# A change to a kernel

A Trainium2 kernel in raw Bass for eight cores. Each change is traced through the code before it is run; then its result is given, and at the end why.

## The inputs

From the reference program:

~~~python
kernel_name = 'mk_recurrent_d1_jaxref_1024_81da50'
def setup_inputs(seed: int = 0):
    np.random.seed(seed)
    _w = jnp.asarray
    def _L0_attn_setup():
        import jax, jax.numpy as jnp
        import numpy as np
        N_HEAD = 16
        LATENT = 32
        def _rotate_half(x):
            xe = x[..., ::2]
            xo = x[..., 1::2]
            return jnp.stack((-xo, xe), axis=-1).reshape(x.shape)
        def _rope_tables(T, latent_dim, dtype):
            inv_freq = 1.0 / 10000.0 ** (jnp.arange(0, latent_dim, 2, dtype=jnp.float32) / latent_dim)
            t = jnp.arange(T, dtype=jnp.float32)
            freqs = jnp.outer(t, inv_freq)
            cos = jnp.repeat(jnp.cos(freqs), 2, axis=-1)[:, :latent_dim]
            sin = jnp.repeat(jnp.sin(freqs), 2, axis=-1)[:, :latent_dim]
            return (cos.astype(dtype), sin.astype(dtype))
        key = jax.random.key(seed)
        ks = jax.random.split(key, 14)
        C = 1024
        hd = C // N_HEAD
        L = LATENT
        s = 0.02
        return {'x': jax.random.normal(ks[0], (4, 2048, C), jnp.float32), 'c_attn_w': jax.random.normal(ks[1], (3 * C, C), jnp.float32) * s, 'c_attn_b': jnp.zeros((3 * C,), jnp.float32), 'q2l_w': jax.random.normal(ks[2], (L, hd), jnp.float32) * s, 'q2l_b': jnp.zeros((L,), jnp.float32), 'kv2l_w': jax.random.normal(ks[3], (L, hd), jnp.float32) * s, 'kv2l_b': jnp.zeros((L,), jnp.float32), 'l2o_w': jax.random.normal(ks[4], (hd, L), jnp.float32) * s, 'l2o_b': jnp.zeros((hd,), jnp.float32), 'wqk_w': jax.random.normal(ks[5], (L, L), jnp.float32) * s, 'wqk_b': jnp.zeros((L,), jnp.float32), 'cproj_w': jax.random.normal(ks[6], (C, C), jnp.float32) * s, 'cproj_b': jnp.zeros((C,), jnp.float32)}
    _L0_attn_in = _L0_attn_setup()
    def _L0_ffn_setup():
        import jax, jax.numpy as jnp
        import numpy as np
        DIM = 1024
        HIDDEN = 3072
        SCALE = 1.0 / 127.0
        def _dequant(w_int, dtype):
            return w_int.astype(dtype) * jnp.asarray(SCALE, dtype)
        key = jax.random.key(seed)
        k_x, k_g, k_u, k_d = jax.random.split(key, 4)
        x = jax.random.normal(k_x, (4, 2048, DIM), dtype=jnp.float32)
        w_gate = jax.random.randint(k_g, (HIDDEN, DIM), -127, 128, dtype=jnp.int32)
        w_up = jax.random.randint(k_u, (HIDDEN, DIM), -127, 128, dtype=jnp.int32)
        w_down = jax.random.randint(k_d, (DIM, HIDDEN), -127, 128, dtype=jnp.int32)
        return {'x': x, 'w_gate': w_gate, 'w_up': w_up, 'w_down': w_down}
    _L0_ffn_in = _L0_ffn_setup()
    _d = {
        "L0_attn_x": _L0_attn_in["x"],
        "L0_attn_c_attn_w": _L0_attn_in["c_attn_w"],
        "L0_attn_c_attn_b": _L0_attn_in["c_attn_b"],
        "L0_attn_q2l_w": _L0_attn_in["q2l_w"],
        "L0_attn_q2l_b": _L0_attn_in["q2l_b"],
        "L0_attn_kv2l_w": _L0_attn_in["kv2l_w"],
        "L0_attn_kv2l_b": _L0_attn_in["kv2l_b"],
        "L0_attn_l2o_w": _L0_attn_in["l2o_w"],
        "L0_attn_l2o_b": _L0_attn_in["l2o_b"],
        "L0_attn_wqk_w": _L0_attn_in["wqk_w"],
        "L0_attn_wqk_b": _L0_attn_in["wqk_b"],
        "L0_attn_cproj_w": _L0_attn_in["cproj_w"],
        "L0_attn_cproj_b": _L0_attn_in["cproj_b"],
        "L0_ffn_w_gate": _L0_ffn_in["w_gate"],
        "L0_ffn_w_up": _L0_ffn_in["w_up"],
        "L0_ffn_w_down": _L0_ffn_in["w_down"],
    }
    _x0 = _d["L0_attn_x"]
    _d["L0_attn_x"] = jax.random.normal(jax.random.fold_in(jax.random.key(seed), 1), (8, 2048, 1024), dtype=_x0.dtype)
    del _x0
    return _d
~~~

## The kernel

This version passes the check below. Parts that the changes do not touch are left out, as marked.

~~~python
import math
import numpy as np
import ml_dtypes
import concourse.bass as bass
import concourse.mybir as mybir
from concourse.bass_utils import run_bass_kernel_spmd
from contextlib import ExitStack
F32 = mybir.dt.float32
BF16 = mybir.dt.bfloat16
I32 = mybir.dt.int32
AF = mybir.ActivationFunctionType
ALU = mybir.AluOpType
AX = mybir.AxisListType
T = 2048
C = 1024
H = 16
HD = 64
L = 32
FF = 3072
NT = T // 128
NCT = C // 128
NHT = FF // 128
S127 = 1.0 / 127.0
SCL = 1.0 / math.sqrt(L)
EPS = 1e-5
NCORES = 8
NEG = -1.0e30
def _rope_tables():
    inv = 1.0 / (10000.0 ** (np.arange(0, L, 2, dtype=np.float64) / L))
    t = np.arange(T, dtype=np.float64)
    fr = np.outer(t, inv)
    cos = np.repeat(np.cos(fr), 2, axis=-1)[:, :L]
    sin = np.repeat(np.sin(fr), 2, axis=-1)[:, :L]
    sins = sin.copy()
    sins[:, 1::2] = -sin[:, 1::2]
    return cos.T.astype(np.float32), sins.T.astype(np.float32)
CB = {}
# ... lines 38 to 42 left out
NCB = _o
CF = {"qb": (0, 1), "kb": (1, 2), "wqkb": (2, 3), "l2ob": (3, 4), "bcp": (4, 12), "eps": (12, 13)}
NCF = 13
CE = {"bq_lo": (0, 128), "bq_hi": (128, 256), "bkv_lo": (256, 384), "bkv_hi": (384, 512),
      "bqkv": (512, 536)}
NCE = 536
def _host_prep(inp):
# ... lines 50 to 60 left out
    def pair(wt):
        m = np.zeros((128, 64), dtype=f)
        m[0:64, 0:32] = wt
        m[64:128, 32:64] = wt
        return m
    bdq = pair(inp["L0_attn_q2l_w"].T)
    bdkv = pair(inp["L0_attn_kv2l_w"].T)
# ... lines 68 to 73 left out
    wqk1 = np.zeros((128, 128), dtype=f)
    wqk2 = np.zeros((128, 128), dtype=f)
    perm = np.zeros((128, 128), dtype=f)
# ... lines 77 to 95 left out
    cf[:, 0] = np.tile(inp["L0_attn_q2l_b"], 4)
    cf[:, 1] = np.tile(inp["L0_attn_kv2l_b"], 4)
    cf[:, 2] = np.tile(inp["L0_attn_wqk_b"], 4)
    cf[:, 3] = np.tile(inp["L0_attn_l2o_b"], 2)
# ... lines 100 to 110 left out
    d["cos"] = np.ascontiguousarray(np.tile(cosT, (4, 1)))
    d["sins"] = np.ascontiguousarray(np.tile(sinsT, (4, 1)))
    return d
_SHARED_SPECS = [
# ... lines 115 to 117 left out
    ("cb", [128, NCB], F32), ("cf", [128, NCF], F32), ("ce", [128, NCE], F32),
    ("cos", [128, T], F32), ("sins", [128, T], F32),
]
UNITS = [(0, 0), (1, 0), (0, 1), (1, 1), (2, 0), (2, 1), (0, 2), (1, 2), (2, 2),
         (3, 0), (3, 1), (3, 2), (0, 3), (1, 3), (2, 3), (3, 3)]
PE0 = ["F0", 0, "F1", 1, 2, 3, "F2", 4, 5, 6, 7, 8, "F3", 9, 10, 11, 12, 13, "V", 14, 15]
ACT0 = ("n0 f0 f1 n1 f2 n2 f3 n3 n4 f4 f5 n5 f6 n6 f7 r0 n7 n8 r1 n9 r2 f8 f9 n10 f10 f11 r3 "
        "n11 n12 r4 r5 n13 r6 n14 r7 f12 f13 f14 f15 n15 r8 r9 r10 r11 r12 f16 f17 f18 f19 f20 "
        "f21 f22 f23 r13 r14").split()
DVE0 = ("s0 s1 s2 s3 s4 s5 d0 s6 d1 s7 s8 d2 s9 d3 s10 d4 s11 d5 s12 d6 s13 d7 s14 d8 s15 "
        "d9 d10 d11 d12 d13 d14 d15").split()
FOLDS = [(kd, 2 * g + a) for g in range(4) for kd in range(2) for a in range(2)
         ] + [(2, p) for p in range(8)]
M_UNITS = [(t, g, c) for t in range(NT) for g in range(4) for c in range(t // 4 + 1)]
X_STEPS = [(g, j, i) for g in range(4) for j in range(4) for i in range(4 * j + 4)]
def x_span(j, i):
    qoff = max(512 * j, 128 * i)
    return qoff, 512 * j + 512 - qoff
def m_width(t, c):
    return 512 if c < t // 4 else 128 * (t % 4 + 1)
def _plan():
    items = []
    size = {"V": 8, "G": 8, "U": 8, "NT": 4, "D": 24, "CF": 2, "BO": 16, "CP": 4}
    plan = []
    first = [("V", tt) for tt in range(NT)]
    for ht in range(NHT):
        for ch in range(4):
            first += [("G", ht, ch), ("U", ht, ch)]
    late = []
# ... lines 147 to 151 left out
    for ch in range(4):
        late += [("CP", d, ch) for d in range(NCT)]
    at = [0]
    def emit(queue, n):
        while n > 0 and queue:
            if at[0] == 0:
                items.append(queue[0])
            m = size[queue[0][0]]
            k = min(n, m - at[0])
            plan.append(("f", len(items) - 1, at[0], at[0] + k))
            n -= k
            at[0] += k
            if at[0] == m:
                queue.pop(0)
                at[0] = 0
    def whole(queue):
        if at[0]:
            emit(queue, size[queue[0][0]] - at[0])
    emit(first, 16)
    plan.append(("R",))
    weight = [4 * m_width(t, c) / 0.96 + 300 for (t, g, c) in M_UNITS]
    per = sum(size[q[0]] for q in first) / sum(weight)
    owed = 0.0
# ... lines 175 to 185 left out
    mm = sum(size[q[0]] if q[0] != "BO" else 4 for q in late if q[0] != "CP" or q[2] < 2)
# ... lines 187 to 206 left out
    return items, plan
ITEMS, PLAN = _plan()
ITEM_NO = {it: k for k, it in enumerate(ITEMS)}
LAST_MM = {"V": 8, "G": 8, "U": 8, "NT": 4, "D": 24, "CF": 2, "BO": 16, "CP": 4}
WEIGHTS = []
for _it in ITEMS:
    if _it[0] in ("G", "U") and _it[2] == 0:
        WEIGHTS.append((_it[0], _it[1]))
    if _it[0] == "D" and _it[2] == 0:
        WEIGHTS += [("D", _it[1], c) for c in range(3)]
    if _it[0] == "CF" and _it[2] == 0:
        WEIGHTS += [("CF", _it[1], a) for a in range(2)]
W_NO = {w: n for n, w in enumerate(WEIGHTS)}
NSLOT = 6
W_DONE = [ITEM_NO[("BO", w[1])] if w[0] == "CF" else ITEM_NO[(w[0], w[1], 3)] for w in WEIGHTS]
def build_nc():
    nc = bass.Bass("TRN2", target_bir_lowering=False)
    dram = {}
    dram["x"] = nc.dram_tensor("x", [T, C], F32, kind="ExternalInput").ap()
    dram["xT"] = nc.dram_tensor("xT", [C, T], F32, kind="ExternalInput").ap()
    for nm, shp, dt in _SHARED_SPECS:
        dram[nm] = nc.dram_tensor(nm, shp, dt, kind="ExternalInput").ap()
    out_h = nc.dram_tensor("out", [C, T], F32, kind="ExternalOutput").ap()
    es = ExitStack()
    with es:
        def alloc(name, shape, dt):
            return es.enter_context(nc.sbuf_tensor(name, shape, dt))
        def sem(name):
            return es.enter_context(nc.semaphore(name))
        cb = alloc("cb_s", [128, NCB], BF16)
        cf = alloc("cf_s", [128, NCF], F32)
        bqk = alloc("bqk", [128, 12], F32)
# ... lines 239 to 244 left out
        qT = alloc("qT", [128, 4 * T], BF16)
        kT = alloc("kT", [128, 4 * T], BF16)
# ... lines 247 to 253 left out
        PS = es.enter_context(nc.psum_tensor("PS", [128, 4096], F32))
        def cst(nm):
            return cb[:, CB[nm][0]:CB[nm][1]]
        def cfc(nm):
            return cf[:, CF[nm][0]:CF[nm][1]]
        def bank(b):
            return PS[:, b * 512:(b + 1) * 512]
# ... lines 261 to 263 left out
        sg = [pT1[:, 0:512], pT1[:, 512:1024]]
        uu = [pT1[:, 1024:1536], pT1[:, 1536:2048]]
        gS = xnT
        off = [0]
        def early(cols, dt):
            o = off[0]
            off[0] += cols * (2 if dt == F32 else 1)
            assert off[0] <= NHT * T, off[0]
            a = hbuf[:, o:off[0]]
            return a.bitcast(F32) if dt == F32 else a
        xst = [early(1024, F32) for _ in range(3)]
        xn = [early(1024, BF16) for _ in range(3)]
        raw = [early(1024, BF16) for _ in range(12)]
        wp = [early(4096, BF16) for _ in range(3)]
        cos_f = early(2048, F32)
        sins_f = early(2048, F32)
# ... lines 280 to 282 left out
        def cec(nm):
            return ce[:, CE[nm][0]:CE[nm][1]]
        hb_f = hbuf[:].bitcast(F32)
        def xt_piece(d, ch):
            return hb_f[:, d * 2048 + ch * 512: d * 2048 + (ch + 1) * 512]
        tmp_f = [hb_f[:, 16384 + b * 512: 16384 + (b + 1) * 512] for b in range(4)]
        def wc(g, d):
            o = g * 1024 + d * 128
            return kT[:, o:o + 128]
        cb_in = sem("cb_in")
        cf_in = sem("cf_in")
        tab_in = sem("tab_in")
        x_in = [sem("x_in%d" % b) for b in range(3)]
        xnT_in = [sem("xnT_in%d" % b) for b in range(3)]
        raw_in = [sem("raw_in%d" % b) for b in range(12)]
        w_in = [sem("w_in%d" % b) for b in range(NSLOT)]
        xt_in = [sem("xt_in%d" % b) for b in range(NCT)]
        out_st = sem("out_st")
# ... lines 301 to 303 left out
        nrm_s = sem("nrm_s")
        bias_mm = sem("bias_mm")
        bias_v = sem("bias_v")
        fold_mm = sem("fold_mm")
        fold_ev = sem("fold_ev")
        qk_mm = sem("qk_mm")
        qk_v = sem("qk_v")
        rope_mm = sem("rope_mm")
        rope_ev = sem("rope_ev")
        full = [sem("full0"), sem("full1")]
        done = [sem("done0"), sem("done1")]
        prod_v = sem("prod_v")
# ... lines 316 to 328 left out
        for (g, j, i) in X_STEPS:
            diag_count.append((diag_count[-1] if diag_count else 0) + (1 if i >= 4 * j else 0))
        def xn_count(tiles, b):
            return 16 * len([t for t in range(tiles) if t % 3 == b])
        def sync_prog(sy):
            sy.dma_start(out=cf[:], in_=dram["cf"]).then_inc(cf_in, 16)
            sy.dma_start(out=ce, in_=dram["ce"]).then_inc(cf_in, 16)
            def transpose(tt):
                sy.wait_ge(nrm_s, tt + 1)
                sy.dma_start_transpose(
                    out=xnT[:].rearrange("p (c t) -> p c t", c=NCT)[:, :, tt * 128:(tt + 1) * 128],
                    in_=xn[tt % 3]).then_inc(xnT_in[tt % 3], 16)
            for tt in range(NT):
                if tt >= 3:
                    transpose(tt - 3)
                sy.dma_start(out=xst[tt % 3], in_=dram["x"][tt * 128:(tt + 1) * 128, :]
                             ).then_inc(x_in[tt % 3], 16)
                if tt == 2:
                    sy.dma_start(out=cos_f, in_=dram["cos"]).then_inc(tab_in, 16)
                    sy.dma_start(out=sins_f, in_=dram["sins"]).then_inc(tab_in, 16)
            for tt in range(NT - 3, NT):
                transpose(tt)
            k = ITEM_NO[("D", 7, 3)]
            sy.wait_ge(full[k % 2], k // 2 + 1)
            sy.wait_ge(full[(k - 1) % 2], (k - 1) // 2 + 1)
            for d in range(NCT):
                sy.dma_start(out=hb_f[:, d * 2048:(d + 1) * 2048],
                             in_=dram["xT"][d * 128:(d + 1) * 128, :]).then_inc(xt_in[d], 16)
            for n in range(32):
                ch, d = n // 8, n % 8
                sy.wait_ge(add_v, n + 1)
                sy.dma_start(out=out_h[d * 128:(d + 1) * 128, ch * 512:(ch + 1) * 512],
                             in_=xt_piece(d, ch)).then_inc(out_st, 16)
            sy.wait_ge(out_st, 32 * 16)
        def gpsimd_prog(po):
            po.dma_start(out=cb[:], in_=dram["cb"]).then_inc(cb_in, 16)
            for n, (kd, p) in enumerate(FOLDS):
                if n >= 12:
                    po.wait_ge(fold_mm, n - 11)
                po.dma_start(out=raw[n % 12], in_=dram["wqkv"][kd * 8 + p]
                             ).then_inc(raw_in[n % 12], 16)
            def weight(n):
                w = WEIGHTS[n]
                if w[0] == "G":
                    src = dram["wg"][w[1]]
                elif w[0] == "U":
                    src = dram["wu"][w[1]]
                elif w[0] == "D":
                    src = dram["wd"][w[1]][:, w[2] * 1024:(w[2] + 1) * 1024]
                else:
                    src = dram["wcp"][2 * w[1] + w[2]]
                po.dma_start(out=slot[n % NSLOT], in_=src).then_inc(w_in[n % NSLOT], 16)
            for n in range(NSLOT):
                weight(n)
            nxt = NSLOT
            for e in PLAN:
                if e[0] == "f" and e[3] == LAST_MM[ITEMS[e[1]][0]]:
                    k = e[1]
                    while nxt < len(WEIGHTS) and W_DONE[nxt - NSLOT] == k:
                        po.wait_ge(full[k % 2], k // 2 + 1)
                        weight(nxt)
                        nxt += 1
                if e[0] == "X":
                    n = e[1]
                    g, j, i = X_STEPS[n]
                    if i >= 4 * j:
                        p3 = pT[n % 2][:].rearrange("p (h q) -> p h q", h=4)[:, :, 0:128]
                        po.wait_ge(x_ev, n + 1)
                        po.affine_select(out=p3, in_=p3, pattern=[[0, 4], [1, 128]],
                                         compare_op=ALU.is_ge, fill=0.0, base=0,
                                         channel_multiplier=-1).then_inc(mask_p, 1)
        def tensor_prog(pe):
            def mm(out, lhsT, rhs, start=True, stop=True):
                return pe.matmul(out, lhsT, rhs, start=start, stop=stop,
                                 skip_group_check=True)
            pe.wait_ge(cf_in, 32)
            bq = cec("bqkv")
            for kd in range(3):
                lo = cec("bq_lo" if kd == 0 else "bkv_lo")
                hi = cec("bq_hi" if kd == 0 else "bkv_hi")
                ev = bq[:, kd * 8:(kd + 1) * 8:2]
                od = bq[:, kd * 8 + 1:(kd + 1) * 8:2]
                mm(bank(4)[:, kd * 4:kd * 4 + 4], lo, ev, True, False)
                ins = mm(bank(4)[:, kd * 4:kd * 4 + 4], hi, od, False, True)
            ins.then_inc(bias_mm, 1)
            pe.wait_ge(cb_in, 16)
            def fold(n):
                kd, p = FOLDS[n]
                b = bank(6 + n % 2)
                pe.wait_ge(raw_in[n % 12], 16 * (n // 12 + 1))
                if n >= 2:
                    pe.wait_ge(fold_ev, n - 1)
                for ct in range(NCT):
                    ins = mm(b[:, ct * 64:(ct + 1) * 64], raw[n % 12][:, ct * 128:(ct + 1) * 128],
                             cst("bdq") if kd == 0 else cst("bdkv"))
                ins.then_inc(fold_mm, 1)
            def qk(u):
                g, ch = UNITS[u]
                pe.wait_ge(fold_ev, 4 * (g + 1))
                for b in range(3):
                    pe.wait_ge(xnT_in[b], xn_count(4 * ch + 4, b))
                if u >= 2:
                    pe.wait_ge(qk_v, 4 * (u - 1))
                for kd in range(2):
                    for ct in range(NCT):
                        ins = mm(bank(2 * (u % 2) + kd),
                                 wp[kd][:, ct * 512 + g * 128: ct * 512 + (g + 1) * 128],
                                 xnT[:, ct * T + ch * 512: ct * T + (ch + 1) * 512],
                                 ct == 0, ct == NCT - 1)
                    ins.then_inc(qk_mm, 1)
            def rope(u):
                qc, qs, kc, ks = rot[u % 2]
                pe.wait_ge(qk_v, 4 * u + 2)
                if u == 0:
                    pe.wait_ge(bias_v, 2)
                if u >= 1:
                    pe.wait_ge(rope_ev, 2 * u - 1)
                mm(bank(4), cst("wqk1"), qc, True, False)
                mm(bank(4), cst("wqk2"), qs, False, True).then_inc(rope_mm, 1)
                pe.wait_ge(qk_v, 4 * u + 4)
                if u >= 1:
                    pe.wait_ge(rope_ev, 2 * u)
                mm(bank(5), cst("ident"), kc, True, False)
                mm(bank(5), cst("perm"), ks, False, True).then_inc(rope_mm, 1)
            for s in PE0:
                if s == "V":
                    for n in range(16, 24):
                        fold(n)
                elif isinstance(s, str):
                    g = int(s[1])
                    for n in range(4 * g, 4 * g + 4):
                        fold(n)
                else:
                    qk(s)
                    if s >= 1:
                        rope(s - 1)
            def item(k, a, b):
                it = ITEMS[k]
                kind = it[0]
                ps = bank(k % 2)
                if a == 0:
                    if k >= 2:
                        pe.wait_ge(done[k % 2], k // 2)
                    else:
                        pe.wait_ge(qk_v, 60)
                if kind == "V":
                    tt = it[1]
                    if a == 0:
                        pe.wait_ge(fold_ev, 24)
                    for ct in range(a, b):
                        ins = mm(ps, xnT[:, ct * T + tt * 128: ct * T + (tt + 1) * 128],
                                 wp[2][:, ct * 512:(ct + 1) * 512], ct == 0, ct == NCT - 1)
                elif kind in ("G", "U"):
                    ht, ch = it[1], it[2]
                    w = W_NO[(kind, ht)]
                    if a == 0 and ch == 0:
                        pe.wait_ge(w_in[w % NSLOT], 16 * (w // NSLOT + 1))
                    for ct in range(a, b):
                        ins = mm(ps, slot[w % NSLOT][:, ct * 128:(ct + 1) * 128],
                                 xnT[:, ct * T + ch * 512: ct * T + (ch + 1) * 512],
                                 ct == 0, ct == NCT - 1)
# ... lines 490 to 495 left out
                elif kind == "D":
                    d, ch = it[1], it[2]
                    for ht in range(a, b):
                        w = W_NO[("D", d, ht // 8)]
                        if ch == 0 and ht % 8 == 0:
                            pe.wait_ge(w_in[w % NSLOT], 16 * (w // NSLOT + 1))
                        if d == 0:
                            pe.wait_ge(prod_v, 4 * ht + ch + 1)
                        ins = mm(ps, slot[w % NSLOT][:, (ht % 8) * 128:(ht % 8 + 1) * 128],
                                 hbuf[:, ht * T + ch * 512: ht * T + (ch + 1) * 512],
                                 ht == 0, ht == NHT - 1)
# ... lines 507 to 536 left out
            def maxima(n):
                t, g, c = M_UNITS[n]
                N = m_width(t, c)
                diag = c == t // 4
                if n == 0:
                    pe.wait_ge(qk_v, 64)
                    pe.wait_ge(rope_ev, 32)
                    pe.wait_ge(fold_ev, 24)
                else:
                    pe.wait_ge(m_v, 2 * n - 1)
                bk = [bank(2 + 2 * ((2 * n + h // 2) % 3) + h % 2) for h in range(4)]
                for h in range(4):
                    hs = slice(32 * h, 32 * h + 32)
                    ins = mm(bk[h][:, 0:N], qT[hs, g * T + t * 128: g * T + (t + 1) * 128],
                             kT[hs, g * T + c * 512: g * T + c * 512 + N], True, not diag)
                    if not diag and h % 2 == 1:
                        ins.then_inc(m_mm, 1)
                if diag:
                    for h in range(4):
                        ins = mm(bk[h][:, N - 128:N], cst("ident"), cst("mneg"), False, True)
                        if h % 2 == 1:
                            ins.then_inc(m_mm, 1)
            def scores(n):
                g, j, i = X_STEPS[n]
                qoff, N = x_span(j, i)
                if n == 0:
                    pe.wait_ge(m_v, 320)
                else:
                    pe.wait_ge(x_ev, n)
                if g == 0 and i == 0:
                    k = ITEM_NO[("NT", j)]
                    pe.wait_ge(done[k % 2], k // 2 + 1)
                for h in range(4):
                    hs = slice(32 * h, 32 * h + 32)
                    mm(bank(4 + h)[:, 0:N], kT[hs, g * T + i * 128: g * T + (i + 1) * 128],
                       qT[hs, g * T + qoff: g * T + qoff + N], True, False)
                for h in range(4):
                    h4 = slice(32 * h, 32 * h + 4)
                    ins = mm(bank(4 + h)[:, 0:N], cst("sel")[h4, g * 128:(g + 1) * 128],
                             negm[h4, qoff:qoff + N], False, True)
                ins.then_inc(x_mm, 1)
            def av(n):
                g, j, i = X_STEPS[n]
                qoff, N = x_span(j, i)
                o = qoff - 512 * j
                idx = 4 * g + j
                if n == 0:
                    pe.wait_ge(m_v, 320)
                    for k in (ITEM_NO[("V", 14)], ITEM_NO[("V", 15)]):
                        pe.wait_ge(done[k % 2], k // 2 + 1)
                if i == 0 and idx >= 1:
                    pe.wait_ge(y_v, 4 * (idx - 1) + 2)
                pe.wait_ge(x_ev, n + 1)
                if i >= 4 * j:
                    pe.wait_ge(mask_p, diag_count[n])
                last = i == 4 * j + 3
                for h in range(4):
                    mm(bank(2)[32 * h:32 * h + 32, o:o + N],
                       vS[:, i * 512 + (4 * g + h) * 32: i * 512 + (4 * g + h + 1) * 32],
                       pT[n % 2][:, h * 512:h * 512 + N], i == 0, last)
                for h in range(4):
                    ins = mm(bank(3)[32 * h:32 * h + 32, o:o + N], cst("ones"),
                             pT[n % 2][:, h * 512:h * 512 + N], i == 0, last)
                ins.then_inc(av_mm, 1)
            for e in PLAN:
                if e[0] == "f":
                    item(e[1], e[2], e[3])
                elif e[0] == "R":
                    rope(15)
                elif e[0] == "M":
                    maxima(e[1])
                elif e[0] == "X":
                    scores(e[1])
                    if e[1] >= 1:
                        av(e[1] - 1)
                else:
                    av(len(X_STEPS) - 1)
        def vector_prog(ve):
            ve.memset(Mt[:], 0.0).then_inc(set_v, 1)
# ... lines 616 to 622 left out
            def stats(tt):
                s = st[:, tt * 16:(tt + 1) * 16]
                x = xst[tt % 3]
                ve.wait_ge(x_in[tt % 3], 16 * (tt // 3 + 1))
                ve.bn_stats(s[:, 0:6], x[:, 0:512]).then_inc(stat_v, 1)
                ve.bn_stats(s[:, 6:12], x[:, 512:1024]).then_inc(stat_v, 1)
                ve.wait_ge(stat_v, 5 * tt + 2)
                ve.bn_aggr(s[:, 12:14], s[:, 0:12]).then_inc(stat_v, 1)
                ve.wait_ge(root_s, tt + 1)
                ve.reciprocal(s[:, 14:15], s[:, 14:15]).then_inc(stat_v, 1)
                ve.wait_ge(stat_v, 5 * tt + 4)
                ve.tensor_scalar(s[:, 15:16], s[:, 12:13], s[:, 14:15], -1.0, ALU.mult, ALU.mult
                                 ).then_inc(stat_v, 1)
            def tables(u):
                g, ch = UNITS[u]
                qc, qs, kc, ks = rot[u % 2]
                sl = slice(ch * 512, (ch + 1) * 512)
                if u == 0:
                    ve.wait_ge(bias_mm, 1)
                    ve.tensor_scalar(bqk[:, 0:4], bank(4)[:, 0:4], cfc("qb"), None, ALU.add
                                     ).then_inc(bias_v, 1)
                    ve.tensor_scalar(bqk[:, 4:12], bank(4)[:, 4:12], cfc("kb"), None, ALU.add
                                     ).then_inc(bias_v, 1)
                    ve.wait_ge(bias_v, 2)
                    ve.wait_ge(tab_in, 32)
                if u >= 2:
                    ve.wait_ge(rope_mm, 2 * (u - 1))
                ve.wait_ge(qk_mm, 2 * u + 1)
                b = bank(2 * (u % 2))
                ve.scalar_tensor_tensor(qc, b, bqk[:, g:g + 1], cos_f[:, sl], ALU.add, ALU.mult
                                        ).then_inc(qk_v, 1)
                ve.scalar_tensor_tensor(qs, b, bqk[:, g:g + 1], sins_f[:, sl], ALU.add, ALU.mult
                                        ).then_inc(qk_v, 1)
                ve.wait_ge(qk_mm, 2 * u + 2)
                b = bank(2 * (u % 2) + 1)
                ve.scalar_tensor_tensor(kc, b, bqk[:, 4 + g:5 + g], cos_f[:, sl],
                                        ALU.add, ALU.mult).then_inc(qk_v, 1)
                ve.scalar_tensor_tensor(ks, b, bqk[:, 4 + g:5 + g], sins_f[:, sl],
                                        ALU.add, ALU.mult).then_inc(qk_v, 1)
            for s in DVE0:
                if s[0] == "s":
                    stats(int(s[1:]))
                else:
                    tables(int(s[1:]))
            def product(ht, ch):
                k = ITEM_NO[("U", ht, ch)]
                n = 4 * ht + ch
                ve.wait_ge(done[k % 2], k // 2 + 1)
                k = ITEM_NO[("G", ht, ch)]
                ve.wait_ge(done[k % 2], k // 2 + 1)
                ve.tensor_tensor(hbuf[:, ht * T + ch * 512: ht * T + (ch + 1) * 512],
                                 sg[n % 2], uu[n % 2], ALU.mult).then_inc(prod_v, 1)
            Mt4 = Mt[:].rearrange("p (t h r) -> p t h r", t=NT, h=4)
            def mp_buf(t, g):
                b = (4 * t + g) % 2
                return mp[:, b * 16:(b + 1) * 16].rearrange("p (h c) -> p h c", h=4)
            def halves(n):
                t, g, c = M_UNITS[n]
                N = m_width(t, c)
                if c == 0 and 4 * t + g >= 2:
                    ve.wait_ge(mt_v, 4 * t + g - 1)
                for hp in range(2):
                    k = 2 * n + hp
                    pr = PS[:, (2 + 2 * (k % 3)) * 512:(4 + 2 * (k % 3)) * 512].rearrange(
                        "p (h q) -> p h q", h=2)
                    ve.wait_ge(m_mm, k + 1)
                    ve.tensor_reduce(mp_buf(t, g)[:, 2 * hp:2 * hp + 2, c], pr[:, :, 0:N],
                                     AX.X, ALU.max).then_inc(m_v, 1)
            def row_max(n):
                t, g, c = M_UNITS[n]
                ve.wait_ge(m_v, 2 * n + 2)
                ve.tensor_reduce(Mt4[:, t, :, g], mp_buf(t, g)[:, :, 0:c + 1], AX.X, ALU.max
                                 ).then_inc(mt_v, 1)
# ... lines 696 to 710 left out
            def gate_out(d, ch):
                n = 4 * d + ch
                k = ITEM_NO[("D", d, ch)]
                s = gS[:, d * T + ch * 512: d * T + (ch + 1) * 512]
                ve.wait_ge(th_s, n + 1)
                ve.scalar_tensor_tensor(s, s, 1.0, bank(k % 2), ALU.add, ALU.mult
                                        ).then_inc(done[k % 2], 1)
            def bias_out():
                for g in range(4):
                    k = ITEM_NO[("BO", g)]
                    ve.wait_ge(done[k % 2], k // 2 + 1)
                ve.tensor_reduce(bout[:], bo_sb[:].rearrange("p (g d k) -> p d g k", g=4, d=8),
                                 AX.XY, ALU.add).then_inc(bo_v, 1)
                ve.wait_ge(bo_v, 1)
                ve.scalar_tensor_tensor(bout[:], cfc("bcp"), 0.5 * S127, bout[:],
                                        ALU.mult, ALU.add).then_inc(bo_v, 1)
# ... lines 727 to 745 left out
            held = []
            to_max = []
            for e in PLAN:
                if e[0] == "M":
                    halves(e[1])
                    for n in to_max:
                        row_max(n)
# ... lines 753 to 779 left out
        def scalar_prog(sc):
            def normalise(tt):
                s = st[:, tt * 16:(tt + 1) * 16]
                sc.wait_ge(stat_v, 5 * tt + 3)
                sc.activation(s[:, 14:15], s[:, 13:14], AF.Sqrt, bias=cfc("eps")
                              ).then_inc(root_s, 1)
                sc.wait_ge(stat_v, 5 * tt + 5)
                if tt >= 3:
                    sc.wait_ge(xnT_in[tt % 3], 16 * (tt // 3))
                sc.activation(xn[tt % 3], xst[tt % 3], AF.Identity, bias=s[:, 15:16],
                              scale=s[:, 14:15]).then_inc(nrm_s, 1)
            def fold_read(n):
                kd, p = FOLDS[n]
                sc.wait_ge(fold_mm, n + 1)
                sc.activation(wp[kd].rearrange("p (c m) -> p c m", c=NCT)[:, :, p * 64:(p + 1) * 64],
                              bank(6 + n % 2).rearrange("p (c m) -> p c m", c=NCT),
                              AF.Identity).then_inc(fold_ev, 1)
            def rope_read(u):
                g, ch = UNITS[u]
                sl = slice(g * T + ch * 512, g * T + (ch + 1) * 512)
                sc.wait_ge(rope_mm, 2 * u + 1)
                sc.activation(qT[:, sl], bank(4), AF.Identity, bias=cfc("wqkb")
                              ).then_inc(rope_ev, 1)
                sc.wait_ge(rope_mm, 2 * u + 2)
                sc.activation(kT[:, sl], bank(5), AF.Identity).then_inc(rope_ev, 1)
            sc.wait_ge(cf_in, 32)
            for s in ACT0:
                if s[0] == "n":
                    normalise(int(s[1:]))
                elif s[0] == "f":
                    fold_read(int(s[1:]))
                else:
                    rope_read(int(s[1:]))
            for e in PLAN:
                if e[0] == "R":
                    rope_read(15)
                elif e[0] == "X":
                    n = e[1]
                    g, j, i = X_STEPS[n]
                    N = x_span(j, i)[1]
# ... lines 820 to 830 left out
                elif e[0] == "f" and e[3] == LAST_MM[ITEMS[e[1]][0]]:
# ... lines 832 to 835 left out
                    if kind == "CP":
                        continue
                    sc.wait_ge(full[k % 2], k // 2 + 1)
                    if kind == "V":
                        sc.activation(vS[:, it[1] * 512:(it[1] + 1) * 512], ps, AF.Identity
                                      ).then_inc(done[k % 2], 1)
                    elif kind in ("G", "U"):
                        n = 4 * it[1] + it[2]
                        if n >= 2:
                            sc.wait_ge(prod_v, n - 1)
                        if kind == "G":
                            sc.activation(sg[n % 2], ps, AF.Silu, scale=S127
# ... lines 848 to 888 left out
~~~

## The check

Each version is built for the chip and then run in the instruction-level simulator with its race detector on. The run must end, and the outputs must be finite and agree with the reference within bounds. A version can fail by a data race, a semaphore race, a deadlock, NaN or inf, wrong values, a read of memory that it has not written, or a refusal by the build. The simulator fills memory that was never written with NaN and refuses most reads of bytes that still belong to an earlier tile.

## Change 1, to the kernel above

~~~diff
--- before.py
+++ after.py
@@ -118,14 +118,14 @@
     ("cb", [128, NCB], F32), ("cf", [128, NCF], F32), ("ce", [128, NCE], F32),
     ("cos", [128, T], F32), ("sins", [128, T], F32),
 ]
-UNITS = [(0, 0), (1, 0), (0, 1), (1, 1), (2, 0), (2, 1), (0, 2), (1, 2), (2, 2),
-         (3, 0), (3, 1), (3, 2), (0, 3), (1, 3), (2, 3), (3, 3)]
-PE0 = ["F0", 0, "F1", 1, 2, 3, "F2", 4, 5, 6, 7, 8, "F3", 9, 10, 11, 12, 13, "V", 14, 15]
-ACT0 = ("n0 f0 f1 n1 f2 n2 f3 n3 n4 f4 f5 n5 f6 n6 f7 r0 n7 n8 r1 n9 r2 f8 f9 n10 f10 f11 r3 "
-        "n11 n12 r4 r5 n13 r6 n14 r7 f12 f13 f14 f15 n15 r8 r9 r10 r11 r12 f16 f17 f18 f19 f20 "
-        "f21 f22 f23 r13 r14").split()
-DVE0 = ("s0 s1 s2 s3 s4 s5 d0 s6 d1 s7 s8 d2 s9 d3 s10 d4 s11 d5 s12 d6 s13 d7 s14 d8 s15 "
-        "d9 d10 d11 d12 d13 d14 d15").split()
+UNITS = [(0, 0), (0, 1), (1, 0), (1, 1), (0, 2), (1, 2), (2, 0), (2, 1), (2, 2),
+         (0, 3), (1, 3), (2, 3), (3, 0), (3, 1), (3, 2), (3, 3)]
+EARLY_HT = 3
+FIRST = [("ff", 0), ("w", 0), ("q", 0),
+         ("ff", 1), ("q", 1), ("w", 1), ("q", 2), ("q", 3),
+         ("ff", 2), ("q", 4), ("q", 5), ("w", 2), ("q", 6), ("q", 7), ("q", 8),
+         ("ff", 3), ("q", 9), ("q", 10), ("q", 11), ("w", 3), ("q", 12), ("q", 13), ("q", 14),
+         ("w", 4), ("w", 5), ("q", 15)]
 FOLDS = [(kd, 2 * g + a) for g in range(4) for kd in range(2) for a in range(2)
          ] + [(2, p) for p in range(8)]
 M_UNITS = [(t, g, c) for t in range(NT) for g in range(4) for c in range(t // 4 + 1)]
@@ -137,10 +137,10 @@
     return 512 if c < t // 4 else 128 * (t % 4 + 1)
 def _plan():
     items = []
-    size = {"V": 8, "G": 8, "U": 8, "NT": 4, "D": 24, "CF": 2, "BO": 16, "CP": 4}
+    size = {"W": 8, "V": 8, "G": 8, "U": 8, "NT": 4, "D": 24, "CF": 2, "BO": 16, "CP": 4}
     plan = []
     first = [("V", tt) for tt in range(NT)]
-    for ht in range(NHT):
+    for ht in range(EARLY_HT, NHT):
         for ch in range(4):
             first += [("G", ht, ch), ("U", ht, ch)]
     late = []
@@ -167,8 +167,34 @@
     def whole(queue):
         if at[0]:
             emit(queue, size[queue[0][0]] - at[0])
+    tiles = list(range(NT))
+    clock = 0
+    def normalise(upto):
+        while tiles and tiles[0] < upto:
+            plan.append(("S", tiles.pop(0)))
+    normalise(6)
+    for what, a in FIRST:
+        if what == "ff":
+            normalise(4 * a + 4)
+            for ht in range(EARLY_HT):
+                for kind in "GU":
+                    emit([(kind, ht, a)], 8)
+                    clock += 8
+                    normalise(6 + clock // 16)
+        elif what == "w":
+            for n in range(4 * a, 4 * a + 4):
+                emit([("W", n)], 8)
+                clock += 2
+        else:
+            normalise(4 * UNITS[a][1] + 4)
+            plan.append(("Q", a))
+            clock += 16
+            normalise(6 + clock // 16)
+            if a >= 1:
+                plan.append(("R", a - 1))
+                clock += 4
     emit(first, 16)
-    plan.append(("R",))
+    plan.append(("R", 15))
     weight = [4 * m_width(t, c) / 0.96 + 300 for (t, g, c) in M_UNITS]
     per = sum(size[q[0]] for q in first) / sum(weight)
     owed = 0.0
@@ -207,7 +233,7 @@
     return items, plan
 ITEMS, PLAN = _plan()
 ITEM_NO = {it: k for k, it in enumerate(ITEMS)}
-LAST_MM = {"V": 8, "G": 8, "U": 8, "NT": 4, "D": 24, "CF": 2, "BO": 16, "CP": 4}
+LAST_MM = {"W": 8, "V": 8, "G": 8, "U": 8, "NT": 4, "D": 24, "CF": 2, "BO": 16, "CP": 4}
 WEIGHTS = []
 for _it in ITEMS:
     if _it[0] in ("G", "U") and _it[2] == 0:
@@ -216,8 +242,10 @@
         WEIGHTS += [("D", _it[1], c) for c in range(3)]
     if _it[0] == "CF" and _it[2] == 0:
         WEIGHTS += [("CF", _it[1], a) for a in range(2)]
+PROD_NO = {it[1:]: n for n, it in enumerate([it for it in ITEMS if it[0] == "U"])}
 W_NO = {w: n for n, w in enumerate(WEIGHTS)}
 NSLOT = 6
+NRAW = 6
 W_DONE = [ITEM_NO[("BO", w[1])] if w[0] == "CF" else ITEM_NO[(w[0], w[1], 3)] for w in WEIGHTS]
 def build_nc():
     nc = bass.Bass("TRN2", target_bir_lowering=False)
@@ -264,7 +292,7 @@
         sg = [pT1[:, 0:512], pT1[:, 512:1024]]
         uu = [pT1[:, 1024:1536], pT1[:, 1536:2048]]
         gS = xnT
-        off = [0]
+        off = [EARLY_HT * T]
         def early(cols, dt):
             o = off[0]
             off[0] += cols * (2 if dt == F32 else 1)
@@ -273,7 +301,7 @@
             return a.bitcast(F32) if dt == F32 else a
         xst = [early(1024, F32) for _ in range(3)]
         xn = [early(1024, BF16) for _ in range(3)]
-        raw = [early(1024, BF16) for _ in range(12)]
+        raw = [early(1024, BF16) for _ in range(NRAW)]
         wp = [early(4096, BF16) for _ in range(3)]
         cos_f = early(2048, F32)
         sins_f = early(2048, F32)
@@ -294,7 +322,7 @@
         tab_in = sem("tab_in")
         x_in = [sem("x_in%d" % b) for b in range(3)]
         xnT_in = [sem("xnT_in%d" % b) for b in range(3)]
-        raw_in = [sem("raw_in%d" % b) for b in range(12)]
+        raw_in = [sem("raw_in%d" % b) for b in range(NRAW)]
         w_in = [sem("w_in%d" % b) for b in range(NSLOT)]
         xt_in = [sem("xt_in%d" % b) for b in range(NCT)]
         out_st = sem("out_st")
@@ -304,8 +332,6 @@
         nrm_s = sem("nrm_s")
         bias_mm = sem("bias_mm")
         bias_v = sem("bias_v")
-        fold_mm = sem("fold_mm")
-        fold_ev = sem("fold_ev")
         qk_mm = sem("qk_mm")
         qk_v = sem("qk_v")
         rope_mm = sem("rope_mm")
@@ -330,6 +356,8 @@
             diag_count.append((diag_count[-1] if diag_count else 0) + (1 if i >= 4 * j else 0))
         def xn_count(tiles, b):
             return 16 * len([t for t in range(tiles) if t % 3 == b])
+        def last_fold(g):
+            return ITEM_NO[("W", 4 * g + 3)]
         def sync_prog(sy):
             sy.dma_start(out=cf[:], in_=dram["cf"]).then_inc(cf_in, 16)
             sy.dma_start(out=ce, in_=dram["ce"]).then_inc(cf_in, 16)
@@ -362,11 +390,10 @@
             sy.wait_ge(out_st, 32 * 16)
         def gpsimd_prog(po):
             po.dma_start(out=cb[:], in_=dram["cb"]).then_inc(cb_in, 16)
-            for n, (kd, p) in enumerate(FOLDS):
-                if n >= 12:
-                    po.wait_ge(fold_mm, n - 11)
-                po.dma_start(out=raw[n % 12], in_=dram["wqkv"][kd * 8 + p]
-                             ).then_inc(raw_in[n % 12], 16)
+            def raw_tile(n):
+                kd, p = FOLDS[n]
+                po.dma_start(out=raw[n % NRAW], in_=dram["wqkv"][kd * 8 + p]
+                             ).then_inc(raw_in[n % NRAW], 16)
             def weight(n):
                 w = WEIGHTS[n]
                 if w[0] == "G":
@@ -380,8 +407,17 @@
                 po.dma_start(out=slot[n % NSLOT], in_=src).then_inc(w_in[n % NSLOT], 16)
             for n in range(NSLOT):
                 weight(n)
+                if n % 2 == 1:
+                    po.wait_ge(x_in[n % 3], 16)
+            for n in range(NRAW):
+                po.wait_ge(nrm_s, n + 1)
+                raw_tile(n)
             nxt = NSLOT
             for e in PLAN:
+                if e[0] == "f" and ITEMS[e[1]][0] == "W" and ITEMS[e[1]][1] + NRAW < 24:
+                    k = e[1]
+                    po.wait_ge(full[k % 2], k // 2 + 1)
+                    raw_tile(ITEMS[k][1] + NRAW)
                 if e[0] == "f" and e[3] == LAST_MM[ITEMS[e[1]][0]]:
                     k = e[1]
                     while nxt < len(WEIGHTS) and W_DONE[nxt - NSLOT] == k:
@@ -408,30 +444,21 @@
                 hi = cec("bq_hi" if kd == 0 else "bkv_hi")
                 ev = bq[:, kd * 8:(kd + 1) * 8:2]
                 od = bq[:, kd * 8 + 1:(kd + 1) * 8:2]
-                mm(bank(4)[:, kd * 4:kd * 4 + 4], lo, ev, True, False)
-                ins = mm(bank(4)[:, kd * 4:kd * 4 + 4], hi, od, False, True)
+                mm(bank(6)[:, kd * 4:kd * 4 + 4], lo, ev, True, False)
+                ins = mm(bank(6)[:, kd * 4:kd * 4 + 4], hi, od, False, True)
             ins.then_inc(bias_mm, 1)
             pe.wait_ge(cb_in, 16)
-            def fold(n):
-                kd, p = FOLDS[n]
-                b = bank(6 + n % 2)
-                pe.wait_ge(raw_in[n % 12], 16 * (n // 12 + 1))
-                if n >= 2:
-                    pe.wait_ge(fold_ev, n - 1)
-                for ct in range(NCT):
-                    ins = mm(b[:, ct * 64:(ct + 1) * 64], raw[n % 12][:, ct * 128:(ct + 1) * 128],
-                             cst("bdq") if kd == 0 else cst("bdkv"))
-                ins.then_inc(fold_mm, 1)
             def qk(u):
                 g, ch = UNITS[u]
-                pe.wait_ge(fold_ev, 4 * (g + 1))
+                for k in (last_fold(g) - 1, last_fold(g)):
+                    pe.wait_ge(done[k % 2], k // 2 + 1)
                 for b in range(3):
                     pe.wait_ge(xnT_in[b], xn_count(4 * ch + 4, b))
                 if u >= 2:
                     pe.wait_ge(qk_v, 4 * (u - 1))
                 for kd in range(2):
                     for ct in range(NCT):
-                        ins = mm(bank(2 * (u % 2) + kd),
+                        ins = mm(bank(2 + 2 * (u % 2) + kd),
                                  wp[kd][:, ct * 512 + g * 128: ct * 512 + (g + 1) * 128],
                                  xnT[:, ct * T + ch * 512: ct * T + (ch + 1) * 512],
                                  ct == 0, ct == NCT - 1)
@@ -443,25 +470,13 @@
                     pe.wait_ge(bias_v, 2)
                 if u >= 1:
                     pe.wait_ge(rope_ev, 2 * u - 1)
-                mm(bank(4), cst("wqk1"), qc, True, False)
-                mm(bank(4), cst("wqk2"), qs, False, True).then_inc(rope_mm, 1)
+                mm(bank(6), cst("wqk1"), qc, True, False)
+                mm(bank(6), cst("wqk2"), qs, False, True).then_inc(rope_mm, 1)
                 pe.wait_ge(qk_v, 4 * u + 4)
                 if u >= 1:
                     pe.wait_ge(rope_ev, 2 * u)
-                mm(bank(5), cst("ident"), kc, True, False)
-                mm(bank(5), cst("perm"), ks, False, True).then_inc(rope_mm, 1)
-            for s in PE0:
-                if s == "V":
-                    for n in range(16, 24):
-                        fold(n)
-                elif isinstance(s, str):
-                    g = int(s[1])
-                    for n in range(4 * g, 4 * g + 4):
-                        fold(n)
-                else:
-                    qk(s)
-                    if s >= 1:
-                        rope(s - 1)
+                mm(bank(7), cst("ident"), kc, True, False)
+                mm(bank(7), cst("perm"), ks, False, True).then_inc(rope_mm, 1)
             def item(k, a, b):
                 it = ITEMS[k]
                 kind = it[0]
@@ -469,12 +484,18 @@
                 if a == 0:
                     if k >= 2:
                         pe.wait_ge(done[k % 2], k // 2)
-                    else:
-                        pe.wait_ge(qk_v, 60)
-                if kind == "V":
+                if kind == "W":
+                    n = it[1]
+                    pe.wait_ge(raw_in[n % NRAW], 16 * (n // NRAW + 1))
+                    for ct in range(NCT):
+                        ins = mm(ps[:, ct * 64:(ct + 1) * 64],
+                                 raw[n % NRAW][:, ct * 128:(ct + 1) * 128],
+                                 cst("bdq") if FOLDS[n][0] == 0 else cst("bdkv"))
+                elif kind == "V":
                     tt = it[1]
-                    if a == 0:
-                        pe.wait_ge(fold_ev, 24)
+                    if a == 0 and tt == 0:
+                        for kf in (last_fold(5) - 1, last_fold(5)):
+                            pe.wait_ge(done[kf % 2], kf // 2 + 1)
                     for ct in range(a, b):
                         ins = mm(ps, xnT[:, ct * T + tt * 128: ct * T + (tt + 1) * 128],
                                  wp[2][:, ct * 512:(ct + 1) * 512], ct == 0, ct == NCT - 1)
@@ -483,6 +504,9 @@
                     w = W_NO[(kind, ht)]
                     if a == 0 and ch == 0:
                         pe.wait_ge(w_in[w % NSLOT], 16 * (w // NSLOT + 1))
+                    if a == 0 and w == 0:
+                        for t3 in range(3):
+                            pe.wait_ge(xnT_in[t3], xn_count(4 * ch + 4, t3))
                     for ct in range(a, b):
                         ins = mm(ps, slot[w % NSLOT][:, ct * 128:(ct + 1) * 128],
                                  xnT[:, ct * T + ch * 512: ct * T + (ch + 1) * 512],
@@ -500,7 +524,7 @@
                         if ch == 0 and ht % 8 == 0:
                             pe.wait_ge(w_in[w % NSLOT], 16 * (w // NSLOT + 1))
                         if d == 0:
-                            pe.wait_ge(prod_v, 4 * ht + ch + 1)
+                            pe.wait_ge(prod_v, PROD_NO[(ht, ch)] + 1)
                         ins = mm(ps, slot[w % NSLOT][:, (ht % 8) * 128:(ht % 8 + 1) * 128],
                                  hbuf[:, ht * T + ch * 512: ht * T + (ch + 1) * 512],
                                  ht == 0, ht == NHT - 1)
@@ -541,7 +565,6 @@
                 if n == 0:
                     pe.wait_ge(qk_v, 64)
                     pe.wait_ge(rope_ev, 32)
-                    pe.wait_ge(fold_ev, 24)
                 else:
                     pe.wait_ge(m_v, 2 * n - 1)
                 bk = [bank(2 + 2 * ((2 * n + h // 2) % 3) + h % 2) for h in range(4)]
@@ -601,15 +624,17 @@
             for e in PLAN:
                 if e[0] == "f":
                     item(e[1], e[2], e[3])
+                elif e[0] == "Q":
+                    qk(e[1])
                 elif e[0] == "R":
-                    rope(15)
+                    rope(e[1])
                 elif e[0] == "M":
                     maxima(e[1])
                 elif e[0] == "X":
                     scores(e[1])
                     if e[1] >= 1:
                         av(e[1] - 1)
-                else:
+                elif e[0] == "E":
                     av(len(X_STEPS) - 1)
         def vector_prog(ve):
             ve.memset(Mt[:], 0.0).then_inc(set_v, 1)
@@ -639,34 +664,29 @@
                 sl = slice(ch * 512, (ch + 1) * 512)
                 if u == 0:
                     ve.wait_ge(bias_mm, 1)
-                    ve.tensor_scalar(bqk[:, 0:4], bank(4)[:, 0:4], cfc("qb"), None, ALU.add
+                    ve.tensor_scalar(bqk[:, 0:4], bank(6)[:, 0:4], cfc("qb"), None, ALU.add
                                      ).then_inc(bias_v, 1)
-                    ve.tensor_scalar(bqk[:, 4:12], bank(4)[:, 4:12], cfc("kb"), None, ALU.add
+                    ve.tensor_scalar(bqk[:, 4:12], bank(6)[:, 4:12], cfc("kb"), None, ALU.add
                                      ).then_inc(bias_v, 1)
                     ve.wait_ge(bias_v, 2)
                     ve.wait_ge(tab_in, 32)
                 if u >= 2:
                     ve.wait_ge(rope_mm, 2 * (u - 1))
                 ve.wait_ge(qk_mm, 2 * u + 1)
-                b = bank(2 * (u % 2))
+                b = bank(2 + 2 * (u % 2))
                 ve.scalar_tensor_tensor(qc, b, bqk[:, g:g + 1], cos_f[:, sl], ALU.add, ALU.mult
                                         ).then_inc(qk_v, 1)
                 ve.scalar_tensor_tensor(qs, b, bqk[:, g:g + 1], sins_f[:, sl], ALU.add, ALU.mult
                                         ).then_inc(qk_v, 1)
                 ve.wait_ge(qk_mm, 2 * u + 2)
-                b = bank(2 * (u % 2) + 1)
+                b = bank(3 + 2 * (u % 2))
                 ve.scalar_tensor_tensor(kc, b, bqk[:, 4 + g:5 + g], cos_f[:, sl],
                                         ALU.add, ALU.mult).then_inc(qk_v, 1)
                 ve.scalar_tensor_tensor(ks, b, bqk[:, 4 + g:5 + g], sins_f[:, sl],
                                         ALU.add, ALU.mult).then_inc(qk_v, 1)
-            for s in DVE0:
-                if s[0] == "s":
-                    stats(int(s[1:]))
-                else:
-                    tables(int(s[1:]))
             def product(ht, ch):
                 k = ITEM_NO[("U", ht, ch)]
-                n = 4 * ht + ch
+                n = PROD_NO[(ht, ch)]
                 ve.wait_ge(done[k % 2], k // 2 + 1)
                 k = ITEM_NO[("G", ht, ch)]
                 ve.wait_ge(done[k % 2], k // 2 + 1)
@@ -746,7 +766,11 @@
             held = []
             to_max = []
             for e in PLAN:
-                if e[0] == "M":
+                if e[0] == "S":
+                    stats(e[1])
+                elif e[0] == "R":
+                    tables(e[1])
+                elif e[0] == "M":
                     halves(e[1])
                     for n in to_max:
                         row_max(n)
@@ -790,29 +814,24 @@
                               scale=s[:, 14:15]).then_inc(nrm_s, 1)
             def fold_read(n):
                 kd, p = FOLDS[n]
-                sc.wait_ge(fold_mm, n + 1)
+                k = ITEM_NO[("W", n)]
                 sc.activation(wp[kd].rearrange("p (c m) -> p c m", c=NCT)[:, :, p * 64:(p + 1) * 64],
-                              bank(6 + n % 2).rearrange("p (c m) -> p c m", c=NCT),
-                              AF.Identity).then_inc(fold_ev, 1)
+                              bank(k % 2).rearrange("p (c m) -> p c m", c=NCT),
+                              AF.Identity).then_inc(done[k % 2], 1)
             def rope_read(u):
                 g, ch = UNITS[u]
                 sl = slice(g * T + ch * 512, g * T + (ch + 1) * 512)
                 sc.wait_ge(rope_mm, 2 * u + 1)
-                sc.activation(qT[:, sl], bank(4), AF.Identity, bias=cfc("wqkb")
+                sc.activation(qT[:, sl], bank(6), AF.Identity, bias=cfc("wqkb")
                               ).then_inc(rope_ev, 1)
                 sc.wait_ge(rope_mm, 2 * u + 2)
-                sc.activation(kT[:, sl], bank(5), AF.Identity).then_inc(rope_ev, 1)
+                sc.activation(kT[:, sl], bank(7), AF.Identity).then_inc(rope_ev, 1)
             sc.wait_ge(cf_in, 32)
-            for s in ACT0:
-                if s[0] == "n":
-                    normalise(int(s[1:]))
-                elif s[0] == "f":
-                    fold_read(int(s[1:]))
-                else:
-                    rope_read(int(s[1:]))
             for e in PLAN:
-                if e[0] == "R":
-                    rope_read(15)
+                if e[0] == "S":
+                    normalise(e[1])
+                elif e[0] == "R":
+                    rope_read(e[1])
                 elif e[0] == "X":
                     n = e[1]
                     g, j, i = X_STEPS[n]
@@ -836,11 +855,13 @@
                     if kind == "CP":
                         continue
                     sc.wait_ge(full[k % 2], k // 2 + 1)
-                    if kind == "V":
+                    if kind == "W":
+                        fold_read(it[1])
+                    elif kind == "V":
                         sc.activation(vS[:, it[1] * 512:(it[1] + 1) * 512], ps, AF.Identity
                                       ).then_inc(done[k % 2], 1)
                     elif kind in ("G", "U"):
-                        n = 4 * it[1] + it[2]
+                        n = PROD_NO[it[1:]]
                         if n >= 2:
                             sc.wait_ge(prod_v, n - 1)
                         if kind == "G":
~~~

### Trace

1. Hunks in order.
- UNITS is reordered. PE0, ACT0 and DVE0 go; EARLY_HT = 3 and FIRST come.
- `_plan` gains kind W (8 matmuls), drops ht 0..2 from `first`, and emits S, W, G/U, Q and R events first.
- LAST_MM gains W; PROD_NO and NRAW = 6 are new.
- `early` starts at EARLY_HT * T; raw and raw_in shrink from 12 to 6.
- fold_mm and fold_ev are removed; `last_fold` is new.
- GpSimd: weights first, with waits on x_in; raw tiles paced by nrm_s, then by full.
- TensorE: bias and rope move to banks 6 and 7, qk to banks 2..5, folds to banks 0 and 1. The waits on `qk_v, 60` and fold_ev go.
- VectorE and ScalarE take S, R and W from PLAN. Product numbers come from PROD_NO.

2. Space in hbuf. Old columns up to sins_f: 6144 (xst) + 3072 (xn) + 12288 (raw) + 12288 (wp) + 8192 (tables) = 41984. New: 6144 start + 6144 + 3072 + 6144 (raw) + 12288 + 8192 = 41984. The 6 raw tiles removed equal the 3 * 2048 columns reserved, so everything allocated after sins_f keeps its place and the assert sees the same total. That closes space.

3. Do early products hit live staging? Products for ht 0..2 write columns 0..6143, below xst at 6144. ht 3 starts at 6144, but its items stand in `first` behind all 16 V items. By then every S, W, Q and R 0..14 has gone by in PLAN, and R 15 follows only the first 16 matmuls, which are V 0 and V 1. xst and xn are last read by normalise and by the transposes; qk(15) waits on all xnT_in. wp[2] is last read by V 15, and product (3,0) waits on `done` for a later item. The overlap is ordered.

4. Do FIRST and UNITS agree? q0 = (0,0) follows w0. q1 = (0,1) follows ff1. q2 = (1,0) and q3 = (1,1) follow w1. q4, q5 = (0,2), (1,2) follow ff2. q6 = (2,0) follows w2. q9 = (0,3) follows ff3. q12 = (3,0) follows w3. w4 and w5 (n = 16..23, V folds) precede q15 and all V items. All 16 units appear once. R 0..14 come from a = 1..15 and R 15 is explicit.

5. Item counts. Each W is emitted whole, so its plan entry is ("f", k, 0, 8) and matches LAST_MM. The increment of full sits in lines of `item` that are left out, but LAST_MM carries W. ScalarE waits `full[k % 2], k // 2 + 1`, and fold_read then increments `done[k % 2]` once. A later W waits `done[k % 2], k // 2`, so banks 0 and 1 are reused only after item k-2 is read. For k = 0 and 1 no wait stands. Did the removed `qk_v, 60` guard something? It guarded qk's banks 0 and 1; qk now uses `bank(2 + 2 * (u % 2) + kd)`, so nothing is there before k = 0.

6. Fold results into qk. qk waits done for last_fold(g)-1 and last_fold(g), which are the last two W of a group, consecutive k and so both parities. Earlier folds sit under the same counts. V 0 waits likewise for last_fold(5), which is W 23. The removed fold_ev waits are all replaced; the one in maxima guarded banks 6 and 7 from folds, which no longer use them.

7. Banks 6 and 7. Bias matmuls write bank 6, VectorE reads it in tables(0) after bias_mm, and rope(0) waits `bias_v, 2` before writing bank 6. rope(u) waits rope_ev 2u-1 and 2u. Maxima, on banks 2..7, wait `qk_v, 64` and `rope_ev, 32`. No two engines meet in a bank there.

8. Deadlock between Q, R and tables? Order: Q0, Q1, R0, Q2, R1. qk(2) needs qk_v 4, from tables(0) at R0, earlier in PLAN. tables(2) needs rope_mm 2, from rope(0). rope(1) needs tables(1) at the same event. The last: rope(15) needs qk_v 62 and 64 from tables(15) at R 15. All three engines walk the same list, so no cycle arises.

9. Normalise. S 0..5 come first. normalise(3) waits xnT_in[0] 16, and SP issues transpose(0) after nrm_s 1, then loads tile 3. None of it depends on TensorE. G(0,0) waits xn_count(4): 32, 16, 16, that is tiles 0..3. ff3 calls normalise(16), so all tiles precede q9. In `stats` the counts keep five stat_v per tile in order. The transposes all stay on SP, so the Trainium skill's DMA warning about two transposing streams is not met.

10. GpSimd. After weights 1, 3, 5 it waits x_in[1], x_in[0], x_in[2] at 16. Can a second load meet that wait? Tile 3's load is issued after nrm_s 1, which itself follows x_in[0] at 16, so no partial counts mix. raw tiles 0..5 wait nrm_s 1..6, supplied by S 0..5. W n then releases raw n+6 after full: W0 gives raw 6, W10 gives raw 16, W17 gives raw 23, the last. W6 needs raw_in[0] 32, and its load came at W0. The full wait also means the old tile was read.

11. Weight slots. ff0 puts G0,U0,G1,U1,G2,U2 in slots 0..5, matching ITEMS order. They stay through ff3. Weight 6 (G3) loads at W_DONE[0] = G(0,3) after its full; weight 11 at U(2,3). TensorE waits w_in 32 for weight 6. `w == 0` carries the xnT wait for each ch; the five items after it follow in queue order.

12. Product numbering. U order is (0,0),(1,0),(2,0),(0,1),... and PROD_NO follows it. ScalarE at n waits `prod_v, n - 1` before reusing sg[n % 2] and uu[n % 2]; D at d = 0 waits PROD_NO + 1. Does VectorE issue early products in time? If they were kept in `held` until an M event, ScalarE would stall at n = 2 and lock. The release lines are left out, so this stays open as a risk, not a finding.

13. Other hidden places: rot's location, and whether pT1 is free this early; also that the closing event is named "E". If rot is one of the `early` buffers, sg and uu do not touch it, but those lines are not printed. VectorE and ScalarE see the new Q event much as VectorE saw R before, with no visible branch.

14. Weighing. No printed line yields a fault: banks, counts, slots and space close. The riskiest new access is the early product into hbuf columns 0..6143, closed by `off = [EARLY_HT * T]`. What remains is a possible lock through `held`, or an alias with pT1, both in unseen lines. The forecast is a pass.

Verdict before the run: it passes the check (chance of passing: 76 in 100).

### Result

The version passed the check.

## Why change 1 passed

A near version deadlocked:

~~~text
DeadlockException: Deadlock detected!
simulate(): machine quiescent with 5 timeline(s) still parked — deadlock:
  Core 0: DVE waits for ACT, ACT waits for DVE.
  Core 0: DVE is stuck at I-8183 (EventSemaphore, just before kernel.py:656): root_s (Sem132) is 7 and must be >= 8. ACT I-9970 (Activation, kernel.py:807) would add 1, but comes 6 instructions after I-9964, where ACT is stuck; 8 more instructions would add to it.
  Core 0: ACT is stuck at I-9964 (EventSemaphore, just before kernel.py:867): prod_v (Sem144) is 1 and must be >= 3. DVE I-8189 (TensorTensor, kernel.py:692) would add 1, but comes 6 instructions after I-8183, where DVE is stuck; 94 more instructions would add to it.
[cut]
~~~

From that version to this one:

~~~diff
--- before.py
+++ after.py
@@ -243,4 +243,5 @@
     if _it[0] == "CF" and _it[2] == 0:
         WEIGHTS += [("CF", _it[1], a) for a in range(2)]
+PROD_NO = {it[1:]: n for n, it in enumerate([it for it in ITEMS if it[0] == "U"])}
 W_NO = {w: n for n, w in enumerate(WEIGHTS)}
 NSLOT = 6
@@ -524,5 +525,5 @@
                             pe.wait_ge(w_in[w % NSLOT], 16 * (w // NSLOT + 1))
                         if d == 0:
-                            pe.wait_ge(prod_v, 4 * ht + ch + 1)
+                            pe.wait_ge(prod_v, PROD_NO[(ht, ch)] + 1)
                         ins = mm(ps, slot[w % NSLOT][:, (ht % 8) * 128:(ht % 8 + 1) * 128],
                                  hbuf[:, ht * T + ch * 512: ht * T + (ch + 1) * 512],
@@ -686,5 +687,5 @@
             def product(ht, ch):
                 k = ITEM_NO[("U", ht, ch)]
-                n = 4 * ht + ch
+                n = PROD_NO[(ht, ch)]
                 ve.wait_ge(done[k % 2], k // 2 + 1)
                 k = ITEM_NO[("G", ht, ch)]
@@ -861,5 +862,5 @@
                                       ).then_inc(done[k % 2], 1)
                     elif kind in ("G", "U"):
-                        n = 4 * it[1] + it[2]
+                        n = PROD_NO[it[1:]]
                         if n >= 2:
                             sc.wait_ge(prod_v, n - 1)
~~~

The easiest break is ScalarE's buffer-reuse wait `sc.wait_ge(prod_v, n - 1)`. FIRST emits G/U for ht 0, 1, 2 at one ch, so products run (0,0), (1,0), (2,0), (0,1). The wait holds only if n counts products in that order. `n = PROD_NO[it[1:]]` gives 0, 1, 2: (1,0) does not wait, and (2,0) waits for 1 product.

The near version used `n = 4 * it[1] + it[2]`, so G(1,0) had n = 4 and waited for prod_v 3. Its message shows exactly that: ACT I-9964 stuck with prod_v 1, needing 3. A second and third product need ACT to read G and U of ht 1 and 2, which lie behind that wait, so the count cannot come. DVE's root_s wait of 8 is in `stats` for tile 7; the Sqrt I-9970 that meets it stands behind the same stuck ACT.

The rule comes from the code and the message: a counting wait must number increments in issue order. VectorE's `n = PROD_NO[(ht, ch)]` must match so both engines pick the same `sg[n % 2]`. In the old kernel G/U ran ht by ht, so the old formula was right there.

On a chip. No chip run of this version is shown, and a pass in the simulator leaves that open.

The trace in hindsight. Step 12 decided it: it recounted the U order against PROD_NO and tied it to `prod_v, n - 1`. It did not work out what the old number would do at (1,0): 4 - 1 = 3 against one product.

Step 8's "All three engines walk the same list, so no cycle arises" is false as a reason: the near version walks the same PLAN and locks. What closes Q, R and tables is the counts given before it in that step.

The other numbers recount correctly, 41984 columns included.

Steps 12 and 13 rested on left-out lines for `held`, rot and pT1. The pass settles, in the simulator, that early products are released in time and that no race was reported on those buffers.

To carry over. When a change reorders the items behind a counting semaphore, recompute each wait's number from the new issue order on the incrementing engine, including the first item whose old formula jumps ahead.
